# A change to a kernel

A Trainium2 kernel in raw Bass. Each change is traced through the code before it is run; then its result is given, and at the end why.

## The inputs

From the reference program:

~~~python
kernel_name = 'mk_gnn_resnorm_d1_gnn_r8_15c3ff'
~~~

The reference program's inputs, by name, type and shape:

~~~text
x: float32 [1250, 768]
src: int32 [41250]
dst: int32 [41250]
edge_weight1: float32 [41250, 1]
L0_gnn_W_ah: float32 [768, 768]
L0_gnn_b_ah: float32 [768]
L0_gnn_W0: float32 [768, 768]
L0_gnn_a_src0: float32 [4, 192]
L0_gnn_a_dst0: float32 [4, 192]
L0_gnn_b0: float32 [768]
L0_gnn_W1: float32 [768, 768]
L0_gnn_a_src1: float32 [4, 192]
L0_gnn_a_dst1: float32 [4, 192]
L0_gnn_b1: float32 [768]
L0_gnn_W2: float32 [768, 768]
L0_gnn_a_src2: float32 [4, 192]
L0_gnn_a_dst2: float32 [4, 192]
L0_gnn_b2: float32 [768]
L0_gnn_W_out: float32 [2304, 768]
L0_gnn_b_out: float32 [768]
~~~

## The kernel

This version passes the check below. Parts that the changes do not touch are left out, as marked.

~~~python
from contextlib import ExitStack
import concourse.bass as bass
from concourse import mybir
N, D = 1250, 768
LAYERS, HEADS = 3, 4
C = D // HEADS
EDGES = 41250
SLOPE = 0.2
EPS = 1e-05
PT = 125
NT = N // PT
KP = 128
KT = D // KP
LH = LAYERS * HEADS
CK = 3
CHUNKS = EDGES // (PT * CK)
FIELD = 7
DSLOTS = 4
SPARE = 8
AHEAD = CHUNKS + SPARE
BANK = 512
COLS = [(c, min(BANK, N - c)) for c in range(0, N, BANK)]
GROUPS = [(g, min(4, NT - g)) for g in range(0, NT, 4)]
HALF = D // 2
HW = C + 1
PAIRS = LH // 2
DEFER = LH - 2
TAKEN = 2 * NT // (PAIRS - 2)
SOME = (TAKEN + 1) // 2
PARTS = 2 * LAYERS
HI_FIRST = 3
HEAD_START = 3
FEAT = 6
EARLY = 1
U_AT = 2
PK = 2 * C // KP
OK = LAYERS * KT
PSLOTS = 4
XSLOTS = 2
VSLOTS = 5
NOBODY = -3.0e38
HUGE = 1.0e30
def gnn_program(nc, x, src, dst, W_ah, b_ah, W_all, a_all, b_all, W_out, b_out, out):
    f32, f32r, f16, bf16, i32 = mybir.dt.float32, mybir.dt.float32r, mybir.dt.float16, mybir.dt.bfloat16, mybir.dt.int32
    ALU, ACT, AX = mybir.AluOpType, mybir.ActivationFunctionType, mybir.AxisListType
    ds = bass.ds
    h_dram = nc.dram_tensor("h_dram", (N, LH, C), f32).ap()
    as_dram = nc.dram_tensor("as_dram", (LH, N), f32).ap()
    u_dram = nc.dram_tensor("u_dram", (2 * LH, N), f32).ap()
    xs_dram = nc.dram_tensor("xs_dram", (NT, KP, OK, PT), f32).ap()
    with ExitStack() as ctx:
        def sb(name, shape, dt=f32):
            return ctx.enter_context(nc.sbuf_tensor(name, shape, dt))
        def sem(name):
            return ctx.enter_context(nc.semaphore(name))
        at = {}
        def region(name, words):
            at[name] = -(-nc.sbuf_base // 32) * 32
            return sb(name, [128, words])
        R_CNT = region("R_CNT", NT * N + 4)
        R_CNTT = region("R_CNTT", NT * N + 4)
        R_SMALL = region("R_SMALL", 4072)
        R_HOUT = region("R_HOUT", 2 * D)
        R_X1 = region("R_X1", 7592)
        R_W = region("R_W", OK * D)
        assert at["R_SMALL"] == at["R_CNTT"] + 4 * (NT * N + 4)
        def up8(words):
            return -(-words // 8) * 8
        def rounded(name, region, start, shape):
            return nc.alloc_sbuf_tensor_at(name, [128, *shape], f32r, offset=at[region] + 4 * start)
        def view(region, start, rows, shape, dt=f32):
            size = 1
            for s in shape:
                size *= s
            words = size * (2 if dt in (f16, bf16) else 4) // 4
            v = region[0:rows, start:start + words]
            if dt != f32:
                v = v.bitcast(dt)
            names = "abcd"[:len(shape)]
            if len(shape) > 1:
                v = v.rearrange(f"p ({' '.join(names)}) -> p {' '.join(names)}",
                                **dict(zip(names[1:], shape[1:])))
            return v, start + words
        cnt, _ = view(R_CNT, 0, PT, (NT, N))
        cntT, _ = view(R_CNTT, 0, PT, (NT, N))
        e_int, o = view(R_X1, 0, CHUNKS, (2, CK, PT), i32)
# ... lines 87 to 91 left out
        chunkno, o_dist = view(R_X1, o, CHUNKS, (2,))
        x1T, _ = view(R_X1, 0, KP, (KT, N))
        xin, _ = view(R_CNTT, 0, PT, (NT, D))
        Wv, o = view(R_SMALL, 0, KP, (VSLOTS, D))
        Wa, _ = view(R_SMALL, o, KP, (2, C), bf16)
        W_ah_sb, o = view(R_W, 0, KP, (KT, D))
        xT, _ = view(R_W, o, KP, (KT, N))
        Wo_sb, _ = view(R_W, 0, KP, (OK, D))
        src1h, o = view(R_SMALL, 0, PT, (CK, N), f16)
        dst1h, o = view(R_SMALL, o, PT, (2, CK, 128), f16)
        diag, o = view(R_SMALL, o, PT, (2 * N - PT + 1,), f16)
        nodes, _ = view(R_SMALL, o, PT, (N,), f16)
        dist, _ = view(R_X1, o_dist, PT, (DSLOTS, CK, PT))
        mask, o = view(R_W, 0, PT, (NT, N), bf16)
        asB, o_slot = view(R_W, o, PT, (2, N))
        masked, _ = view(R_SMALL, KT * HALF, PT, (2, N), bf16)
        z, _ = view(R_SMALL, KT * HALF + N, PT, (2, NT, LH))
        uT, _ = view(R_SMALL, KT * HALF, 2 * LH, (N,))
        x1_hi = rounded("x1_hi", "R_CNT", 0, (KT, N))
        x1_lo = rounded("x1_lo", "R_X1", 0, (KT, N))
        w_raw, _ = view(R_SMALL, 0, KP, (KT, HALF))
        wb = up8(o_slot)
        Wl_hi = [rounded("Wl_hi0", "R_CNT", up8(KT * N), (KT, HALF)), rounded("Wl_hi1", "R_W", wb, (KT, HALF))]
        Wl_lo = [rounded("Wl_lo0", "R_CNT", up8(KT * N) + KT * HALF, (KT, HALF)),
                 rounded("Wl_lo1", "R_W", wb + KT * HALF, (KT, HALF))]
        uB1, o = view(R_CNT, 0, PT, (2, N))
        prob, o = view(R_CNT, o, PT, (PSLOTS, N))
        uB0, o = view(R_CNT, o, PT, (2, N))
        uB = [uB0, uB1]
        expo, _ = view(R_CNT, o, PT, (XSLOTS, N))
        hB, _ = view(R_SMALL, 0, PT, (2, NT, HW))
        masked2, o2 = view(R_W, o_slot, PT, (TAKEN, N), bf16)
        z2, o2 = view(R_W, o2, PT, (2, NT, LH))
        amax_late, _ = view(R_W, o2 + N, PT, (NT,))
        uT2, _ = view(R_W, o2, 2 * LH, (N,))
        att, o = view(R_X1, 0, PT, (NT, 2 * C))
        xsT, _ = view(R_X1, o, KP, (PK, N))
        Wo_hi = rounded("Wo_hi", "R_CNTT", 0, (OK, D))
        Wo_lo = rounded("Wo_lo", "R_W", 0, (OK, D))
        xs_first, _ = view(R_CNT, KT * N, KP, (OK, PT))
        xs_raw = [view(R_CNT, KT * N + OK * PT, KP, (OK, PT))[0], view(R_CNT, 0, KP, (OK, PT))[0]]
        xs_hi = [rounded("xs_hi0", "R_X1", 0, (OK, PT)), rounded("xs_hi1", "R_CNT", up8(2 * N), (OK, PT))]
        xs_lo = [rounded("xs_lo0", "R_X1", up8(OK * PT), (OK, PT)), rounded("xs_lo1", "R_CNT", up8(2 * N) + up8(OK * PT), (OK, PT))]
        early = OK - PK
        xres, _ = view(R_HOUT, 0, PT, (2, D))
        yt, o = view(R_SMALL, OK * D - NT * N - 4, PT, (2, D))
        boB, _ = view(R_SMALL, o, PT, (D,))
        yo, _ = view(R_X1, 2 * up8(OK * PT), PT, (2, D))
        h_outs, _ = view(R_HOUT, 0, 128, (2, D))
        h_out = h_outs[0:PT]
        aB = h_outs
        ident = sb("ident", [128, 128])
        ident16 = diag[:, N - PT:N]
        zero16 = diag[:, 0:PT]
        before = sb("before", [NT, NT])
        u_place = sb("u_place", [128, NT * 2 * LH])
        u = u_place[0:PT].rearrange("p (t h) -> p t h", t=NT)
        V = u_place[:, 0:KT * 2 * LH].rearrange("p (k h) -> p k h", k=KT)
# ... lines 150 to 166 left out
        ps = ctx.enter_context(nc.psum_tensor("ps", [128, 8 * BANK], f32))
        bank = lambda b: ps[:, b * BANK:(b + 1) * BANK]
        def out_at(q, t):
            return t * 256 + (3 * BANK if q == 1 and t >= 4 else 0)
        OWN_FIRST = list(range(4, NT)) + list(range(4))
        names = """edges_in x_in wah_in small_in consts_made edges_f edgesT_ps edgesT_sb reach_sb reachT_ps
            ab_sb rows_ps table_sb xT_ps xT_even xT_odd dst_ready dist_done onehot_ready onehot_free acc_ready acc_free
            v_made x1_ps x1_sb asad_ps asadT_sb as_stored
            cntT_ps cntT_sb masked_done max_made mask_ready scores_ready b_pair_sb uT_ps uT_sb u_stored
            x1_hi x1_lo x1_used late_as_in late_moved w_in w_hi w_lo h_ps h_sb x_ready exp_done p_ready p_used hB_ones
            rsum_sb rinv_sb out_evac attT_ps attT_sb xs_stored xs_free u_used wo_in
            first_in late_hi late_lo bo_in wo_hi wo_used wo_lo xs_hi xs_lo res_used y_ps y_sum stat_done std_done yo_ready chain pchain amax_done""".split()
        S = {n: sem(n) for n in names}
        asB_in = [sem("asB_in0"), sem("asB_in1")]
        h_stored = [sem("h_stored0"), sem("h_stored1")]
        uB_in = [sem("uB_in0"), sem("uB_in1")]
        hB_in = [sem("hB_in0"), sem("hB_in1")]
        xs_in = [sem("xs_in0"), sem("xs_in1")]
        res_in = [sem("res_in0"), sem("res_in1")]
        a_in = [sem(f"a_in{l}") for l in range(LAYERS)]
        wv_in = [sem(f"wv_in{i}") for i in range(VSLOTS)]
        out_stored = [sem("out_stored0"), sem("out_stored1")]
        block = ctx.enter_context(nc.Block())
        def chunks_of(eng, b):
            v = eng.value_load(table[0:1, ds(b, 1)], min_val=SPARE << 2 * FIELD,
                               max_val=(AHEAD + CHUNKS * NT + 1 << 2 * FIELD) - 1)
            n = 1 << FIELD
            return eng.snap(v % n), eng.snap(v // n % n), eng.snap(v // (n * n))
        @block.sync
        def _(sp):
# ... lines 197 to 202 left out
            sp.wait_ge(S["acc_ready"], NT)
            for l in range(LAYERS):
                if l > 0:
                    sp.wait_ge(S["v_made"], 2 * HEADS * KT * l)
# ... lines 207 to 213 left out
            def load_w(n):
                if n > 0:
                    sp.wait_ge(S["w_lo"], n)
                sp.dma_start(w_raw, W_all[n // 2].rearrange("(k p) f -> p k f", p=KP)
                             [:, :, n % 2 * HALF:(n % 2 + 1) * HALF]).then_inc(S["w_in"], 16)
            def load_as(hh):
                if hh >= 2:
                    sp.wait_ge(S["max_made"], NT * (hh - 1))
                sp.dma_start(asB[:, hh % 2], as_dram[hh:hh + 1].broadcast_to((PT, N))).then_inc(asB_in[hh % 2], 16)
            def load_late_as(p):
                sp.dma_start(asB[:, 0], as_dram[ds(DEFER + p // 2, 1)].broadcast_to((PT, N))).then_inc(S["late_as_in"], 16)
            sp.wait_ge(S["v_made"], 2 * HEADS * KT * LAYERS)
            load_w(0)
            sp.wait_ge(S["x1_ps"], KT)
# ... lines 228 to 234 left out
            for hh in range(2, DEFER):
                load_as(hh)
                if hh % 2 and 2 + hh // 2 < PARTS:
                    load_w(2 + hh // 2)
            sp.wait_ge(S["uT_sb"], len(GROUPS))
# ... lines 240 to 242 left out
            def load_u(p, q):
                sp.dma_start(uB[q], uu[ds(2 * p + q, 1)].broadcast_to((PT, 2, N))).then_inc(uB_in[q], 16)
            def load_h(p, q):
                sp.dma_start(hB[:, q, :, 0:C].rearrange("n t (o c) -> n t o c", o=1), h_dram.rearrange("(t n) h c -> n t h c", n=PT)[:, :, ds(2 * p + q, 1)]
                             ).then_inc(hB_in[q], 16)
            sp.wait_ge(S["h_ps"], NT * (PARTS - 1))
            load_u(0, 0)
            load_late_as(0)
            sp.wait_ge(h_stored[0], 16 * (NT // 2 + 1))
            sp.wait_ge(h_stored[1], 16 * (NT // 2 + 1))
            sp.wait_ge(S["hB_ones"], 1)
            for q in range(2):
                load_h(0, q)
            sp.wait_ge(S["h_ps"], NT * PARTS)
            load_u(0, 1)
            sp.wait_ge(h_stored[0], 16 * (LAYERS * NT // 2 + 1))
            sp.wait_ge(h_stored[1], 16 * (LAYERS * NT // 2 + 1))
            def load_pair(p):
                for q in range(2):
                    sp.wait_ge(S["u_used"], 2 * p + q - 1)
                    load_u(p, q)
                    sp.wait_ge(S["p_used"], PSLOTS + NT * (2 * p + q - 1))
                    load_h(p, q)
            with sp.Fori(1, PAIRS - 2) as p:
                load_pair(p)
                sp.wait_ge(S["max_made"], NT * DEFER + TAKEN * p)
                load_late_as(p)
            load_pair(PAIRS - 2)
            sp.wait_ge(S["uT_sb"], 2 * len(GROUPS))
            for w in range(2):
                rows = slice(w * LH + DEFER, (w + 1) * LH)
                sp.dma_start(u_dram[rows], uT2[rows]).then_inc(S["u_stored"], 16)
            sp.wait_ge(S["u_stored"], 16 * 3)
            load_pair(PAIRS - 1)
            sp.wait_ge(S["xs_stored"], 16 * PK * (PAIRS - 1))
            sp.wait_ge(S["u_used"], LH - 1)
            sp.dma_start(xs_first[:, 0:early], xs_dram[0, :, 0:early]).then_inc(S["first_in"], 16)
            sp.wait_ge(S["u_used"], LH)
            sp.dma_start(xs_raw[1][:, 0:early], xs_dram[1, :, 0:early]).then_inc(xs_in[1], 16)
            def load_xs(t):
                if t >= 3:
                    sp.wait_ge(S["xs_hi"], t - 2)
                    sp.wait_ge(S["xs_lo"], t - 2)
                sp.dma_start(xs_raw[t % 2], xs_dram[t]).then_inc(xs_in[t % 2], 16)
            def load_res(t):
                if t >= 2:
                    sp.wait_ge(S["res_used"], t - 1)
                sp.dma_start(xres[:, t % 2], x[t * PT:(t + 1) * PT]).then_inc(res_in[t % 2], 16)
            def store(t):
                sp.wait_ge(S["yo_ready"], t + 1)
                sp.dma_start(out[t * PT:(t + 1) * PT], yo[:, t % 2]).then_inc(out_stored[t % 2], 16)
            for t in range(2):
                load_res(t)
            sp.wait_ge(S["p_used"], PSLOTS + LH * NT)
            sp.dma_start(boB, b_out.broadcast_to((PT, D))).then_inc(S["bo_in"], 16)
            sp.wait_ge(S["xs_stored"], 16 * PK * PAIRS)
            load_xs(2)
            for t in range(3, NT):
                load_xs(t)
                load_res(t - 1)
                store(t - 3)
            load_res(NT - 1)
            for t in range(NT - 3, NT):
                store(t)
            sp.wait_ge(out_stored[0], 16 * (NT // 2))
            sp.wait_ge(out_stored[1], 16 * (NT // 2))
        @block.gpsimd
        def _(pool):
            n = [0]
            def link(ins):
                n[0] += 1
                ins.then_inc(S["pchain"], 1)
                pool.wait_ge(S["pchain"], n[0])
            link(nc.gpsimd.memset(ident[:], 0.0))
            link(nc.gpsimd.affine_select(out=ident[:], in_=ident[:], compare_op=ALU.not_equal, fill=1.0,
                                         base=0, pattern=[[-1, 128]], channel_multiplier=1))
            link(nc.gpsimd.memset(before[:], 1.0))
            link(nc.gpsimd.affine_select(out=before[:], in_=before[:], compare_op=ALU.is_gt, fill=0.0,
                                         base=0, pattern=[[1, NT]], channel_multiplier=-1))
            link(nc.gpsimd.memset(diag, 0.0))
# ... lines 323 to 334 left out
            pool.wait_ge(S["w_lo"], PARTS)
            nc.gpsimd.memset(hB[:, :, :, C:HW], 1.0).then_inc(S["hB_ones"], 1)
            def store_pair(p):
                for k in range(PK):
                    pool.wait_ge(S["attT_sb"], 9 * p + 3 * k + 4)
                    pool.dma_start(xs_dram.rearrange("t p k n -> p k t n")[:, ds(PK * p + k, 1)],
                                   xsT[:, k].rearrange("p (o t n) -> p o t n", o=1, n=PT)).then_inc(S["xs_stored"], 16)
                pool.wait_ge(S["xs_stored"], 16 * PK * (p + 1))
                pool.sem_inc(S["xs_free"], 1)
# ... lines 344 to 352 left out
        def _(act):
# ... lines 354 to 356 left out
            def distances(b, c, g):
                act.wait_ge(S["dst_ready"], g + 1)
                act.wait_ge(S["edgesT_sb"], 2)
                for k in range(CK):
                    nc.scalar.activation(dist[:, ds(g % DSLOTS, 1), k], nodes[:, ds(b * PT, PT)].rearrange("p (o n) -> p o n", o=1),
                                         ACT.Abs, bias=edgeT[:, 0, k, ds(c, 1)], scale=-1.0).then_inc(S["dist_done"], 1)
# ... lines 363 to 375 left out
            def counts_out(b2, half):
                act.wait_ge(S["acc_ready"], 2 * b2 + half + 1)
                nc.scalar.copy(cnt[:, ds(2 * b2 + half, 1)],
                               ps[0:PT, half * 3 * BANK:half * 3 * BANK + N].rearrange("p (o n) -> p o n", o=1)
                               ).then_inc(S["acc_free"], 1)
            act.sem_inc(S["dist_done"], CK * AHEAD)
# ... lines 382 to 394 left out
            for step in range(KT * KT):
# ... lines 396 to 400 left out
                if step % KT == KT - 1:
                    m = step // KT
                    act.wait_ge(S["x1_ps"], m + 1)
                    o = (m % 2) * 3 * BANK
                    nc.scalar.activation(x1T[:, m], ps[:, o:o + N], ACT.Relu, bias=b_ah_sb[:, m:m + 1]
                                         ).then_inc(S["x1_sb"], 1)
            def round_w(n, slot):
                act.wait_ge(S["w_in"], 16 * n + 16)
                nc.scalar.copy(Wl_hi[slot][:], w_raw).then_inc(S["w_hi"], 1)
            act.wait_ge(S["mask_ready"], NT - KT)
            round_w(0, 0)
            act.wait_ge(S["x1_sb"], KT)
            for m in range(KT):
                act.wait_ge(S["mask_ready"], NT - KT + m + 1)
                nc.scalar.copy(x1_hi[:, m], x1T[:, m]).then_inc(S["x1_hi"], 1)
            act.wait_ge(S["v_made"], 2 * HEADS * KT * LAYERS)
            act.wait_ge(S["x1_used"], KT)
            nc.scalar.copy(asadT, ps[0:2 * LH, 0:N]).then_inc(S["asadT_sb"], 1)
            act.wait_ge(S["as_stored"], 16)
            act.wait_ge(S["asad_ps"], 1)
            act.sem_inc(h_stored[0], 16)
            act.sem_inc(h_stored[1], 16)
            def shifts_out(first, place):
                for i, (g, w) in enumerate(GROUPS):
                    act.wait_ge(S["uT_ps"], first + i + 1)
                    nc.scalar.copy(place[:, g * PT:(g + w) * PT], bank(5 + i)[0:2 * LH, 0:w * PT]).then_inc(S["uT_sb"], 1)
            def h_part(l, c, last):
                for t in range(NT):
                    i, slot = 5 * c + t // 2, (5 * c + t // 2) % 2
                    act.wait_ge(S["h_ps"], NT * (2 * l + c) + t + 1)
                    if t % 2 == 0:
                        act.wait_ge(h_stored[slot], 16 * (NT // 2 * l + i // 2 + 1))
                    nc.scalar.copy(h_out[:, slot, t % 2 * HALF:(t % 2 + 1) * HALF],
                                   bank((2 * c + t) % 4)[0:PT, 0:HALF]).then_inc(S["h_sb"], 1)
                    if t % 2:
                        act.wait_ge(S["h_sb"], NT * (2 * l + c) + t + 5)
                        act.dma_start(h_dram.rearrange("(t p) (m h) c -> p t m (h c)", p=PT, h=2)
                                      [:, t - 1:t + 1, ds(2 * l + c, 1)],
                                      h_out[:, slot].rearrange("p (t o f) -> p t o f", t=2, o=1)
                                      ).then_inc(h_stored[slot], 16)
                    if t == 0 and not (last and c == 1):
                        round_w(2 * l + c + 1, 1 - c)
                    if t == U_AT and last and c == 1:
                        shifts_out(0, uT)
            def exp_tile(p, r):
                p, r = p + r // (2 * NT), r % (2 * NT)
                n = 2 * NT * p + r
                act.wait_ge(S["x_ready"], n + 1)
                act.wait_ge(S["p_used"], n + 1)
                act.wait_ge(S["scores_ready"], 1)
                nc.scalar.activation(prob[:, r % PSLOTS], expo[:, r % XSLOTS], ACT.Exp,
                                     bias=s02[:, r % NT, ds(2 * p + r // NT, 1)]).then_inc(S["exp_done"], 1)
            act.sem_inc(S["exp_done"], XSLOTS)
            act.sem_inc(S["out_evac"], NT + 1)
            act.sem_inc(S["attT_sb"], 1)
            with act.Fori(0, LAYERS - 1) as l:
                for c in range(2):
                    h_part(l, c, False)
            for c in range(2):
                h_part(LAYERS - 1, c, True)
            def head_out(p, q):
                act.wait_ge(S["rinv_sb"], 2 * p + q + 1)
                if q == 0:
                    act.wait_ge(S["attT_ps"], 9 * p + 1)
                for t in range(NT):
                    o = out_at(q, t)
                    nc.scalar.activation(att[:, t, q * C:(q + 1) * C], ps[0:PT, o:o + C], ACT.Copy,
                                         scale=rinv[:, q, t:t + 1]).then_inc(S["out_evac"], 1)
            def features(p, k):
                if k == 0:
                    act.wait_ge(S["xs_free"], p + 1)
                    nc.scalar.copy(b_pair[:], b_all_sb[:, ds(PK * p, PK)]).then_inc(S["b_pair_sb"], 1)
                    act.wait_ge(S["b_pair_sb"], p + 1)
                for i, (g, w) in enumerate(GROUPS):
                    act.wait_ge(S["attT_ps"], 9 * p + 3 * k + i + 2)
                    nc.scalar.activation(xsT[:, k, g * PT:(g + w) * PT], bank(5 + i)[:, 0:w * PT], ACT.Relu,
                                         bias=b_pair[:, k:k + 1]).then_inc(S["attT_sb"], 1)
            def pair(p, last, shifts_here=False):
                for r in range(NT, 2 * NT if last else 3 * NT):
                    exp_tile(p, r)
                    if shifts_here and r == NT:
                        shifts_out(len(GROUPS), uT2)
                    if r == NT + EARLY:
                        head_out(p, 0)
                    if r == 2 * NT + EARLY:
                        head_out(p, 1)
                    if not last and r >= 3 * NT - PK:
                        features(p, r - (3 * NT - PK))
                if last:
                    act.wait_ge(S["p_ready"], LH * NT)
                    act.wait_ge(S["wo_in"], 16)
                    for k in range(HI_FIRST):
                        round_wo(k)
                    head_out(p, 1)
                    for k in range(PK):
                        features(p, k)
            def round_wo(k):
                nc.scalar.copy(Wo_hi[:, k], Wo_sb[:, k]).then_inc(S["wo_hi"], 1)
            for r in range(NT):
                exp_tile(0, r)
            with act.Fori(0, PAIRS - 2) as p:
                pair(p, False)
            pair(PAIRS - 2, False, shifts_here=True)
            pair(PAIRS - 1, True)
            act.wait_ge(xs_in[1], 16)
            act.wait_ge(S["p_used"], PSLOTS + LH * NT)
            nc.scalar.copy(xs_hi[1][:, 0:early], xs_raw[1][:, 0:early]).then_inc(S["xs_hi"], 1)
            act.wait_ge(S["attT_sb"], 9 * PAIRS + 1)
            nc.scalar.copy(xs_hi[1][:, early:OK], xsT[:, :, PT:2 * PT]).then_inc(S["late_hi"], 1)
            for k in range(HI_FIRST, OK):
                round_wo(k)
            for t in range(NT):
                if 2 <= t + 1 < NT:
                    act.wait_ge(S["y_ps"], t)
                    if t == 1:
                        act.wait_ge(S["late_lo"], 1)
                    act.wait_ge(xs_in[(t + 1) % 2], 16 * ((t + 2) // 2 if t % 2 == 0 else (t + 1) // 2))
                    nc.scalar.copy(xs_hi[(t + 1) % 2][:], xs_raw[(t + 1) % 2]).then_inc(S["xs_hi"], 1)
                act.wait_ge(S["stat_done"], t + 1)
                nc.scalar.activation(rstd[:, t % 2, 0:1], mv[:, t % 2, 1:2], ACT.Sqrt, bias=epsc[:, 0:1]).then_inc(S["std_done"], 1)
        @block.vector
        def _(dve):
            n = [0]
            def link(ins):
                n[0] += 1
                ins.then_inc(S["chain"], 1)
                dve.wait_ge(S["chain"], n[0])
# ... lines 528 to 533 left out
            dve.wait_ge(S["consts_made"], 1)
            link(nc.vector.tensor_scalar(reach[:, 0], blkpos[:, 1], span[:, 0:1], None, ALU.is_ge))
            link(nc.vector.tensor_scalar(reach[:, 1], blkpos[:, 0], span[:, 1:2], None, ALU.is_le))
            link(nc.vector.tensor_tensor(reach[:, 0], reach[:, 0], reach[:, 1], ALU.mult))
            link(nc.vector.tensor_scalar(reach[:, 2], reach[:, 0], chunkno[:, 0:1], None, ALU.mult))
            nc.vector.tensor_scalar(reach[:, 3], reach[:, 0], chunkno[:, 1:2], None, ALU.mult).then_inc(S["reach_sb"], 1)
            nc.vector.memset(edgeT[:, 0, :, CHUNKS:CHUNKS + 2], -1.0)
            for which in range(2):
# ... lines 542 to 545 left out
            link(nc.vector.tensor_reduce(ab[:, 0:2], bank(2)[0:NT, 0:256].rearrange("p (w c) -> p w c", w=2)[:, :, 0:CHUNKS],
                                         axis=AX.X, op=ALU.max))
            link(nc.vector.tensor_scalar(ab[:, 0:1], ab[:, 0:1], 1.0, None, ALU.max))
            link(nc.vector.tensor_scalar(ab[:, 2:3], ab[:, 0:1], -1.0, CHUNKS + 1.0, ALU.mult, ALU.add))
            link(nc.vector.tensor_tensor(ab[:, 1:2], ab[:, 1:2], ab[:, 2:3], ALU.max))
            link(nc.vector.tensor_tensor(ab[:, 2:3], ab[:, 0:1], ab[:, 1:2], ALU.add))
            nc.vector.tensor_scalar(ab[:, 2:3], ab[:, 2:3], -float(CHUNKS), None, ALU.add).then_inc(S["ab_sb"], 1)
            dve.wait_ge(S["rows_ps"], 1)
            nc.vector.tensor_scalar(row[0:1, 0], bank(3)[0:1, 0:NT], -1.0, float(CHUNKS), ALU.mult, ALU.add)
            nc.vector.tensor_copy(row[0:1, 1], bank(3)[0:1, NT:2 * NT])
            link(nc.vector.tensor_scalar(row[0:1, 2], bank(3)[0:1, 2 * NT:3 * NT], float(SPARE), None, ALU.add))
            link(nc.vector.tensor_scalar(row[0:1, 1], row[0:1, 1], FIELD, None, ALU.logical_shift_left))
            link(nc.vector.tensor_scalar(row[0:1, 2], row[0:1, 2], 2 * FIELD, None, ALU.logical_shift_left))
            link(nc.vector.tensor_tensor(row[0:1, 0], row[0:1, 0], row[0:1, 1], ALU.bitwise_or))
            link(nc.vector.tensor_tensor(table[0:1], row[0:1, 0], row[0:1, 2], ALU.bitwise_or))
            dve.sem_inc(S["table_sb"], 1)
            dve.sem_inc(S["onehot_ready"], CK * AHEAD)
            with dve.Fori(0, NT) as b:
                first, end, ahead = chunks_of(dve, b)
                with dve.Fori(first, end) as c:
                    g = ahead + c
                    for k in range(CK):
                        dve.wait_ge(S["onehot_free"], CK * g + k + 1)
                        nc.vector.tensor_scalar(src1h[:, k], nodes, edgeT[:, 1, k, ds(c, 1)], None,
                                                ALU.is_equal).then_inc(S["onehot_ready"], 1)
            for i in range(1, KT * len(GROUPS), 2):
                k, (g, w) = i // len(GROUPS), GROUPS[i % len(GROUPS)]
                dve.wait_ge(S["xT_ps"], i + 1)
                nc.vector.tensor_copy(xT[:, k, g * PT:(g + w) * PT], bank(4 + i % 4)[:, 0:w * PT]).then_inc(S["xT_odd"], 1)
            for l in range(LAYERS):
                dve.wait_ge(a_in[l], 16)
                for k in range(KT):
# ... lines 578 to 594 left out
            def rest_w(n):
                dve.wait_ge(S["w_hi"], n + 1)
                nc.vector.tensor_tensor(Wl_lo[n % 2][:], w_raw, Wl_hi[n % 2][:].bitcast(f32), ALU.subtract
                                        ).then_inc(S["w_lo"], 1)
# ... lines 599 to 605 left out
            link(nc.vector.tensor_copy(asad[:], bank(7)[0:PT, 0:NT * 2 * LH].rearrange("p (t h) -> p t h", t=NT)))
            nc.vector.tensor_scalar(s08[:], asad[:, :, 0:LH], 1.0 - SLOPE, None, ALU.mult)
            link(nc.vector.tensor_scalar(s02[:], asad[:, :, 0:LH], SLOPE, None, ALU.mult))
            dve.sem_inc(S["scores_ready"], 1)
            dve.wait_ge(S["mask_ready"], NT)
            dve.wait_ge(S["v_made"], 2 * HEADS * KT * LAYERS)
            rest_w(1)
            for hh in range(DEFER):
                dve.wait_ge(asB_in[hh % 2], 16 * (hh // 2 + 1))
                if hh % 2 == 0 and 0 < hh // 2 < PARTS - 1:
                    rest_w(hh // 2 + 1)
                for b in range(NT):
# ... lines 618 to 623 left out
            def shifts(h0, h1, z):
                ad = asad[:, :, LH + h0:LH + h1]
                z0, z1 = z[:, 0, :, 0:h1 - h0], z[:, 1, :, 0:h1 - h0]
                dve.wait_ge(S["max_made"], NT * h1)
                link(nc.vector.tensor_tensor(z0, amax[:, :, h0:h1], ad, ALU.add))
                link(nc.vector.tensor_scalar(z1, z0, SLOPE, None, ALU.mult))
                link(nc.vector.tensor_tensor(z0, z0, z1, ALU.max))
                link(nc.vector.tensor_scalar(z1, ad, SLOPE, None, ALU.mult))
                link(nc.vector.tensor_tensor(u[:, :, h0:h1], ad, z0, ALU.subtract))
                link(nc.vector.tensor_tensor(u[:, :, LH + h0:LH + h1], z1, z0, ALU.subtract))
                dve.sem_inc(S["amax_done"], 1)
            for w in range(2):
                link(nc.vector.memset(u[:, :, w * LH + DEFER:(w + 1) * LH], 0.0))
            shifts(0, DEFER, z)
            def exponent_tile(p, r):
                p, r = p + r // (2 * NT), r % (2 * NT)
                n = 2 * NT * p + r
                q = r // NT
                if r % NT == 0:
                    dve.wait_ge(uB_in[q], 16 * p + 16)
                dve.wait_ge(S["exp_done"], n + 1)
                nc.vector.scalar_tensor_tensor(out=expo[:, r % XSLOTS], in0=uB[q][:, 0],
                                               scalar=s08[:, r % NT, ds(2 * p + q, 1)], in1=uB[q][:, 1],
                                               op0=ALU.add, op1=ALU.max).then_inc(S["x_ready"], 1)
                if r % NT == NT - 1:
                    dve.wait_ge(S["x_ready"], n + 1)
                    dve.sem_inc(S["u_used"], 1)
            def weight_tile(p, r):
                p, r = p + r // (2 * NT), r % (2 * NT)
                dve.wait_ge(S["exp_done"], 2 * NT * p + r + XSLOTS + 1)
                nc.vector.scalar_tensor_tensor(out=prob[:, r % PSLOTS], in0=prob[:, r % PSLOTS], scalar=HUGE,
                                               in1=cntT[:, r % NT], op0=ALU.min, op1=ALU.mult
                                               ).then_inc(S["p_ready"], 1)
            def invert(p, q):
                dve.wait_ge(S["p_used"], 2 * NT * p + NT * (q + 1) + PSLOTS)
                dve.wait_ge(S["out_evac"], NT * (2 * p + q + 1) + 1)
                for t0, t1 in ((0, 4), (4, NT)):
                    o = out_at(q, t0)
                    ins = nc.vector.tensor_scalar(rsum[:, q, t0:t1], ps[0:PT, o:o + (t1 - t0) * 256]
                                                  .rearrange("p (t w) -> p t w", w=256)[:, :, C], 1e-16, None, ALU.add)
                ins.then_inc(S["rsum_sb"], 1)
                dve.wait_ge(S["rsum_sb"], 2 * p + q + 1)
                nc.vector.reciprocal(rinv[:, q], rsum[:, q]).then_inc(S["rinv_sb"], 1)
            def late_ready(pp, e):
                dve.wait_ge(S["late_as_in"], 16 * (2 * pp + e) + 16)
                dve.wait_ge(S["late_moved"], pp + 1)
                dve.wait_ge(S["max_made"], NT * (DEFER + pp) + e * TAKEN)
            def late_max(pp, e, j):
                b = e * TAKEN + j
                nc.vector.tensor_tensor_reduce(out=masked2[:, j], in0=mask[:, b], in1=asB[:, 0], scale=1.0,
                                               scalar=NOBODY, op0=ALU.add, op1=ALU.max,
                                               accum_out=amax_late[:, b:b + 1]).then_inc(S["max_made"], 1)
            def late_move(pp):
                dve.wait_ge(S["max_made"], NT * (DEFER + pp) + NT)
                nc.vector.tensor_copy(amax[:, :, ds(DEFER + pp, 1)].rearrange("p t o -> p (t o)"), amax_late
                                      ).then_inc(S["late_moved"], 1)
            def pair(p, last, late=None):
                for r in range(EARLY + 1, (2 * NT if last else 2 * NT + EARLY + 1)):
                    if late is not None and r == NT:
                        late_ready(*late)
                    if not (last and r + XSLOTS >= 2 * NT):
                        exponent_tile(p, r + XSLOTS)
                    weight_tile(p, r)
                    if r == NT + EARLY:
                        if late is not None:
                            for j in range(SOME):
                                late_max(*late, j)
                        invert(p, 0)
                if late is not None:
                    for j in range(SOME, TAKEN):
                        late_max(*late, j)
                invert(p, 1)
                if late is not None and late[1] == 1:
                    late_move(late[0])
            for r in range(XSLOTS):
                exponent_tile(0, r)
            for r in range(EARLY + 1):
                exponent_tile(0, r + XSLOTS)
                weight_tile(0, r)
            dve.wait_ge(S["h_ps"], NT * PARTS)
            dve.sem_inc(S["late_moved"], 1)
            with dve.Fori(0, (PAIRS - 2) // 2) as pp:
                for e in range(2):
                    pair(2 * pp + e, False, late=(pp, e))
            dve.wait_ge(S["late_moved"], 3)
            shifts(DEFER, LH, z2)
            pair(PAIRS - 2, False)
            pair(PAIRS - 1, True)
            def rest_wo(k):
                dve.wait_ge(S["wo_hi"], k + 1)
                dve.wait_ge(S["wo_used"], k + 1)
                nc.vector.tensor_tensor(Wo_lo[:, k], Wo_sb[:, k], Wo_hi[:, k].bitcast(f32), ALU.subtract
                                        ).then_inc(S["wo_lo"], 1)
            def rest_xs(t):
                dve.wait_ge(S["xs_hi"], t)
                nc.vector.tensor_tensor(xs_lo[t % 2][:], xs_raw[t % 2], xs_hi[t % 2][:].bitcast(f32), ALU.subtract
                                        ).then_inc(S["xs_lo"], 1)
# ... lines 721 to 732 left out
            for t in range(NT):
# ... lines 734 to 736 left out
                dve.wait_ge(S["y_ps"], t + 1)
                y_ps = ps[0:PT, (1 - i) * 2 * BANK:(2 - i) * 2 * BANK].rearrange("p (c f) -> p c f", c=2)[:, :, 0:HALF]
                ins = nc.vector.tensor_tensor(yt[:, i].rearrange("p (c f) -> p c f", c=2), y_ps,
                                              boB.rearrange("p (c f) -> p c f", c=2), ALU.add)
# ... lines 741 to 757 left out
        def _(pe):
            mm = nc.tensor.matmul
            pe.wait_ge(S["consts_made"], 1)
            pe.wait_ge(S["edges_f"], 1)
# ... lines 762 to 771 left out
            pe.wait_ge(S["ab_sb"], 1)
            mm(bank(3)[0:1, 0:NT], ab[:, 0:1], ident[0:NT, 0:NT], start=True, stop=True)
            mm(bank(3)[0:1, NT:2 * NT], ab[:, 1:2], ident[0:NT, 0:NT], start=True, stop=True)
            mm(bank(3)[0:1, 2 * NT:3 * NT], ab[:, 2:3], before[:], start=True, stop=False)
            mm(bank(3)[0:1, 2 * NT:3 * NT], ab[:, 0:1], ident[0:NT, 0:NT], start=False, stop=True).then_inc(S["rows_ps"], 1)
            pe.wait_ge(S["table_sb"], 1)
            pe.wait_ge(S["edgesT_sb"], 2)
            pe.sem_inc(S["onehot_free"], CK * AHEAD + CK)
            pe.sem_inc(S["acc_free"], 2)
            with pe.Fori(0, NT // 2) as b2:
                for half in range(2):
                    b = 2 * b2 + half
                    acc = ps[0:PT, half * 3 * BANK:half * 3 * BANK + N]
                    first, end, ahead = chunks_of(pe, b)
                    pe.wait_ge(S["acc_free"], b + 1)
                    for o, w in COLS:
                        mm(acc[:, o:o + w], ident16, diag[:, ds((N - PT) - b * PT + o, w)], start=True, stop=False,
                           skip_group_check=True)
                    with pe.Fori(first, end) as c:
                        g = ahead + c
                        pe.wait_ge(S["dst_ready"], g + 1 + DSLOTS)
                        for k in range(CK):
                            pe.wait_ge(S["onehot_ready"], CK * g + k + 1)
                            for o, w in COLS:
                                ins = mm(acc[:, o:o + w],
                                         dst1h[:, ds(g % 2, 1), k, 0:PT].rearrange("p o n -> p (o n)"),
                                         src1h[:, k, o:o + w], start=False, stop=False, skip_group_check=True)
                            ins.then_inc(S["onehot_free"], 1)
                    for o, w in COLS:
                        ins = mm(acc[:, o:o + 2], zero16, diag[:, 0:2], start=False, stop=True,
                                 skip_group_check=True)
                    ins.then_inc(S["acc_ready"], 1)
# ... lines 804 to 816 left out
            for m in range(KT):
                if m >= 2:
                    pe.wait_ge(S["x1_sb"], m - 1)
                for k in range(KT):
                    for o, w in COLS:
                        oo = (m % 2) * 3 * BANK + o
                        ins = mm(ps[:, oo:oo + w], W_ah_sb[:, k, m * KP:(m + 1) * KP], xT[:, k, o:o + w],
                                 start=(k == 0), stop=(k == KT - 1))
                    if k == KT - 1:
# ... lines 826 to 835 left out
            pe.wait_ge(S["x1_sb"], KT)
            pe.wait_ge(S["v_made"], 2 * HEADS * KT * LAYERS)
            for k in range(KT):
                for o, w in COLS:
                    ins = mm(ps[0:2 * LH, o:o + w], V[:, k], x1T[:, k, o:o + w], start=(k == 0), stop=(k == KT - 1))
                ins.then_inc(S["x1_used"], 1)
            pe.wait_ge(S["cntT_sb"], NT * len(GROUPS))
# ... lines 843 to 847 left out
            pe.sem_inc(S["h_sb"], 4)
            pe.sem_inc(S["p_used"], PSLOTS)
            pe.wait_ge(S["x1_hi"], KT)
            pe.wait_ge(S["x1_lo"], KT)
            def h_part(l, c, last):
                pe.wait_ge(S["w_hi"], 2 * l + c + 1)
                pe.wait_ge(S["w_lo"], 2 * l + c + 1)
                for t in range(NT):
                    pe.wait_ge(S["h_sb"], NT * (2 * l + c) + t + 1)
                    for k in range(KT):
                        for n, (xx, ww) in enumerate(((x1_hi, Wl_hi), (x1_hi, Wl_lo), (x1_lo, Wl_hi))):
                            ins = mm(bank((2 * c + t) % 4)[0:PT, 0:HALF], xx[:, k, t * PT:(t + 1) * PT], ww[c][:, k],
                                     start=(k == 0 and n == 0), stop=(k == KT - 1 and n == 2))
                    ins.then_inc(S["h_ps"], 1)
                    if t == U_AT and last and c == 1:
                        shifts(1)
            def shifts(count):
                pe.wait_ge(S["amax_done"], count)
                for i, (g, w) in enumerate(GROUPS):
                    for tt in range(w):
                        ins = nc.tensor.transpose(bank(5 + i)[0:2 * LH, tt * PT:(tt + 1) * PT], u[:, g + tt],
                                                  ident[0:PT, 0:PT])
                    ins.then_inc(S["uT_ps"], 1)
            with pe.Fori(0, LAYERS - 1) as l:
                for c in range(2):
                    h_part(l, c, False)
            for c in range(2):
                h_part(LAYERS - 1, c, True)
            pe.wait_ge(S["uT_sb"], len(GROUPS))
            pe.wait_ge(S["h_sb"], 4 + PARTS * NT)
            pe.sem_inc(S["attT_ps"], 1)
            def tile(p, r):
                p, r = p + r // (2 * NT), r % (2 * NT)
                q, j = r // NT, r % NT
                if j == 0:
                    pe.wait_ge(hB_in[q], 16 * p + 16)
                pe.wait_ge(S["p_ready"], 2 * NT * p + r + 1)
                for t in OWN_FIRST:
                    if j == 0 and t == 4:
                        pe.wait_ge(S["out_evac"], NT * (2 * p + q) + 1)
                        if q == 1:
                            pe.wait_ge(S["attT_sb"], 9 * p + 1)
                    if j == 0 and t in (0, 2):
                        pe.wait_ge(S["out_evac"], NT * (2 * p + q) + t + 3)
                    o = out_at(q, t)
                    ins = mm(ps[0:PT, o:o + HW], prob[:, r % PSLOTS, t * PT:(t + 1) * PT], hB[:, q, j],
                             start=(j == 0 and t % 2 == 0), stop=(j == NT - 1), skip_group_check=True)
                ins.then_inc(S["p_used"], 1)
            def features(p, k):
                if k == 0:
                    pe.wait_ge(S["out_evac"], NT * (2 * p + 3) + 1)
                for i, (g, w) in enumerate(GROUPS):
                    if k > 0:
                        pe.wait_ge(S["attT_sb"], 9 * p + 3 * (k - 1) + i + 2)
                    else:
                        pe.wait_ge(S["attT_sb"], 9 * p + 1)
                    for t in range(w):
                        ins = nc.tensor.transpose(bank(5 + i)[:, t * PT:(t + 1) * PT],
                                                  att[:, g + t, k * KP:(k + 1) * KP], ident[0:PT, 0:PT])
                    ins.then_inc(S["attT_ps"], 1)
            def pair(p, last, shifts_here=False):
                for r in range(FEAT, 2 * NT if last else 2 * NT + FEAT):
                    if shifts_here and r == NT:
                        pe.wait_ge(S["uT_sb"], 2 * len(GROUPS))
                    tile(p, r)
                    if r >= 2 * NT + FEAT - PK:
                        features(p, r - (2 * NT + FEAT - PK))
            for r in range(FEAT):
                tile(0, r)
            with pe.Fori(0, PAIRS - 2) as p:
                pair(p, False)
            pe.wait_ge(S["attT_sb"], 9 * (PAIRS - 2) + 1)
# ... lines 920 to 925 left out
            for k in range(OK):
# ... lines 927 to 931 left out
                for c in range(2):
                    o = (2 + c) * BANK
                    ins = mm(ps[0:PT, o:o + HALF], xs_first[:, k] if k < early else xsT[:, k - early, 0:PT], Wo_sb[:, k, c * HALF:(c + 1) * HALF],
                             start=(k == 0), stop=(k == OK - 1))
                ins.then_inc(S["wo_used"], 1)
            pe.wait_ge(S["wo_used"], OK)
            pe.sem_inc(S["y_ps"], 1)
            for t in range(1, NT):
# ... lines 940 to 944 left out
                for k in range(OK):
# ... lines 946 to 950 left out
                    for c in range(2):
                        o = ((1 - i) * 2 + c) * BANK
                        half = slice(c * HALF, (c + 1) * HALF)
                        for n, (xx, ww) in enumerate(((xs_hi, Wo_hi), (xs_hi, Wo_lo), (xs_lo, Wo_hi))):
                            ins = mm(ps[0:PT, o:o + HALF], xx[i][:, k], ww[:, k, half],
                                     start=(k == 0 and n == 0), stop=(k == OK - 1 and n == 2))
                ins.then_inc(S["y_ps"], 1)
_OUT = (N, D)
def kernel(**inputs):
# ... lines 960 to 964 left out
    arrays = {
        "x": i["x"], "src": i["src"], "dst": i["dst"],
        "W_ah": i[p + "W_ah"],
        "b_ah": i[p + "b_ah"].reshape(KT, KP).T,
        "W_all": np.stack([i[f"{p}W{l}"] for l in range(LAYERS)]),
        "a_all": np.stack([np.stack([i[f"{p}a_src{l}"].reshape(D), i[f"{p}a_dst{l}"].reshape(D)])
                           for l in range(LAYERS)]),
        "b_all": np.stack([i[f"{p}b{l}"] for l in range(LAYERS)]).reshape(OK, KP).T,
        "W_out": i[p + "W_out"],
        "b_out": i[p + "b_out"].reshape(1, D),
# ... lines 975 to 977 left out
    args = [nc.dram_tensor(k, v.shape, mybir.dt.from_np(v.dtype), kind="ExternalInput").ap()
            for k, v in arrays.items()]
    args.append(nc.dram_tensor("out_0", _OUT, mybir.dt.float32, kind="ExternalOutput").ap())
# ... lines 981 to 984 left out
~~~

## The check

Each version is built for the chip and then run in the instruction-level simulator with its race detector on. The run must end, and the outputs must be finite and agree with the reference within bounds. A version can fail by a data race, a semaphore race, a deadlock, NaN or inf, wrong values, a read of memory that it has not written, or a refusal by the build. The simulator fills memory that was never written with NaN and refuses most reads of bytes that still belong to an earlier tile.

## Change 1, to the kernel above

~~~diff
--- before.py
+++ after.py
@@ -26,16 +26,16 @@
 PAIRS = LH // 2
 DEFER = LH - 2
 TAKEN = 2 * NT // (PAIRS - 2)
-SOME = (TAKEN + 1) // 2
+LATE_AT = (4, 7, 10, 14, 17)
 PARTS = 2 * LAYERS
 HI_FIRST = 3
 HEAD_START = 3
 FEAT = 6
-EARLY = 1
+EARLY = 2
 U_AT = 2
 PK = 2 * C // KP
 OK = LAYERS * KT
-PSLOTS = 4
+PSLOTS = 5
 XSLOTS = 2
 VSLOTS = 5
 NOBODY = -3.0e38
@@ -115,7 +115,8 @@
         Wl_lo = [rounded("Wl_lo0", "R_CNT", up8(KT * N) + KT * HALF, (KT, HALF)),
                  rounded("Wl_lo1", "R_W", wb + KT * HALF, (KT, HALF))]
         uB1, o = view(R_CNT, 0, PT, (2, N))
-        prob, o = view(R_CNT, o, PT, (PSLOTS, N))
+        prob4, o = view(R_CNT, o, PT, (PSLOTS - 1, N))
+        prob = [prob4[:, i] for i in range(PSLOTS - 1)] + [view(R_HOUT, 0, PT, (N,))[0]]
         uB0, o = view(R_CNT, o, PT, (2, N))
         uB = [uB0, uB1]
         expo, _ = view(R_CNT, o, PT, (XSLOTS, N))
@@ -291,9 +292,9 @@
             def store(t):
                 sp.wait_ge(S["yo_ready"], t + 1)
                 sp.dma_start(out[t * PT:(t + 1) * PT], yo[:, t % 2]).then_inc(out_stored[t % 2], 16)
+            sp.wait_ge(S["p_used"], PSLOTS + LH * NT)
             for t in range(2):
                 load_res(t)
-            sp.wait_ge(S["p_used"], PSLOTS + LH * NT)
             sp.dma_start(boB, b_out.broadcast_to((PT, D))).then_inc(S["bo_in"], 16)
             sp.wait_ge(S["xs_stored"], 16 * PK * PAIRS)
             load_xs(2)
@@ -448,7 +449,7 @@
                 act.wait_ge(S["x_ready"], n + 1)
                 act.wait_ge(S["p_used"], n + 1)
                 act.wait_ge(S["scores_ready"], 1)
-                nc.scalar.activation(prob[:, r % PSLOTS], expo[:, r % XSLOTS], ACT.Exp,
+                nc.scalar.activation(prob[r % PSLOTS], expo[:, r % XSLOTS], ACT.Exp,
                                      bias=s02[:, r % NT, ds(2 * p + r // NT, 1)]).then_inc(S["exp_done"], 1)
             act.sem_inc(S["exp_done"], XSLOTS)
             act.sem_inc(S["out_evac"], NT + 1)
@@ -651,7 +652,7 @@
             def weight_tile(p, r):
                 p, r = p + r // (2 * NT), r % (2 * NT)
                 dve.wait_ge(S["exp_done"], 2 * NT * p + r + XSLOTS + 1)
-                nc.vector.scalar_tensor_tensor(out=prob[:, r % PSLOTS], in0=prob[:, r % PSLOTS], scalar=HUGE,
+                nc.vector.scalar_tensor_tensor(out=prob[r % PSLOTS], in0=prob[r % PSLOTS], scalar=HUGE,
                                                in1=cntT[:, r % NT], op0=ALU.min, op1=ALU.mult
                                                ).then_inc(S["p_ready"], 1)
             def invert(p, q):
@@ -679,19 +680,16 @@
                                       ).then_inc(S["late_moved"], 1)
             def pair(p, last, late=None):
                 for r in range(EARLY + 1, (2 * NT if last else 2 * NT + EARLY + 1)):
-                    if late is not None and r == NT:
+                    if late is not None and r == EARLY + 1:
                         late_ready(*late)
                     if not (last and r + XSLOTS >= 2 * NT):
                         exponent_tile(p, r + XSLOTS)
                     weight_tile(p, r)
+                    for j in range(TAKEN):
+                        if late is not None and LATE_AT[j] == r:
+                            late_max(*late, j)
                     if r == NT + EARLY:
-                        if late is not None:
-                            for j in range(SOME):
-                                late_max(*late, j)
                         invert(p, 0)
-                if late is not None:
-                    for j in range(SOME, TAKEN):
-                        late_max(*late, j)
                 invert(p, 1)
                 if late is not None and late[1] == 1:
                     late_move(late[0])
@@ -890,7 +888,7 @@
                     if j == 0 and t in (0, 2):
                         pe.wait_ge(S["out_evac"], NT * (2 * p + q) + t + 3)
                     o = out_at(q, t)
-                    ins = mm(ps[0:PT, o:o + HW], prob[:, r % PSLOTS, t * PT:(t + 1) * PT], hB[:, q, j],
+                    ins = mm(ps[0:PT, o:o + HW], prob[r % PSLOTS][:, t * PT:(t + 1) * PT], hB[:, q, j],
                              start=(j == 0 and t % 2 == 0), stop=(j == NT - 1), skip_group_check=True)
                 ins.then_inc(S["p_used"], 1)
             def features(p, k):
~~~

### Trace

1. The diff, hunk by hunk.
- Constants: `SOME` is removed, `LATE_AT = (4, 7, 10, 14, 17)` is added, `EARLY` goes 1 to 2, `PSLOTS` 4 to 5.
- `prob`: becomes a list. Four slots stay in R_CNT as `prob4`, and the fifth is words 0..1249 of R_HOUT, rows 0..124.
- Sync: the `p_used` wait moves ahead of `load_res(0)` and `load_res(1)`, which write `xres` in R_HOUT.
- Scalar, vector and tensor engines: `prob[:, r % PSLOTS]` becomes `prob[r % PSLOTS]`.
- Vector `pair`: `late_ready` moves from r = 10 to r = 3, and the five `late_max` calls spread over r = 4, 7, 10, 14, 17.

2. Constants. NT = 10, LH = 12, PAIRS = 6, DEFER = 10, TAKEN = 20 // 4 = 5, so `LATE_AT` has one entry per j. A pair has 20 tiles and 20 % 5 = 0, so slot numbers stay fixed across the runtime loop. `SOME` has no printed use left.

3. Space. `prob4` takes (4, 1250) words, as the old `prob` did, so `uB0` at 7500 and `expo` at 10000 do not move. R_HOUT has 1536 words and the new slot takes 1250. Nothing grows. Operands: the new slot is fp32 SBUF at partition 0, written by ScalarE, read and written by VectorE and read by TensorE. `[:, t * PT:(t + 1) * PT]` on the 2-D view gives 125 columns. All are legal, and in0, in1 and out start in one quadrant.

4. Slot recycling. Can Exp n overwrite a slot still in use? `pe.sem_inc(S["p_used"], PSLOTS)` gives 5, and Exp n waits `p_used >= n + 1`, so n = 5 needs tile 0 finished on TensorE; n = 24 needs 25, hence tile 19. The five-slot ring is right in itself. The other uses of the constant (`PSLOTS + NT * (2 * p + q - 1)`, `invert`, `PSLOTS + LH * NT`) carry the same offset. Closed by `act.wait_ge(S["p_used"], n + 1)`.

5. EARLY = 2: can the engines block each other? Vector runs tiles 0..2 first, with exponents up to tile 4, then r = 3..22. At r = 12 it computes exponent 14, which needs `exp_done >= 15`, that is 2 + 13 exponentials. Scalar does Exp 12 before `head_out(p, 0)`, so 13 are done. `invert(0, 0)` needs `p_used >= 15`, tiles 0..9. TensorE tile 10 then stops at `out_evac >= 13` until `head_out` has run; Scalar needs only `p_used >= 13` for Exp 12. No cycle. At r = 22, Exp 22 needs 23 where 25 is available. `features(p, 0)` on TensorE follows tile 23 and Scalar's follows Exp 27, which needs `p_used >= 28`, tile 22. In the last pair Vector ends at r = 19 and `invert(p, 0)` still runs at 12. No deadlock here.

6. The late maxima. Does `late_ready` at r = 3 of pair 1 wait for something behind it? It needs `late_as_in >= 32`, so `load_late_as(1)`. Sync issues that after `load_pair(1)`, whose last wait is `p_used >= 25`, tiles 0..19 of pair 0; those weights come before Vector enters pair(1). It also needs `max_made >= 105`, and pair 0's five late maxima are done by r = 17. Next, does `masked2` at R_W word `o_slot` overwrite `Wl_hi1`, still read by the h matmuls? `dve.wait_ge(S["h_ps"], NT * PARTS)` precedes the loop, so all 60 groups have finished. The next asB load waits `max_made`, and `late_move` waits the full ten. Closed.

7. `load_res`. `xres` shares R_HOUT with the fifth slot. The moved wait asks for `p_used >= 5 + 120`, when every weight tile has been read by its matmuls. Those matmuls follow the exponentials and the vector rewrites. Closed by `sp.wait_ge(S["p_used"], PSLOTS + LH * NT)`.

8. The other end of R_HOUT: who uses it before the first Exp into slot 4? `h_out = h_outs[0:PT]` lies in R_HOUT, two slots of 768 words. `h_part` copies PSUM into `h_out[:, slot, ...]` and then runs `act.dma_start(h_dram..., h_out[:, slot]...).then_inc(h_stored[slot], 16)`. Words 0..1249 cover slot 0 completely and words 768..1249 of slot 1. In the last call (l = 2, c = 1) i runs 5..9: t = 7 stores slot 0 (i = 8), t = 9 stores slot 1 (i = 9).

9. Which stores has Scalar waited for? At t = 6 it waits `h_stored[0] >= 16 * (10 + 4 + 1)` = 240, and at t = 8 `h_stored[1] >= 240`. Each semaphore begins with 16 from `act.sem_inc`, and each slot gets 15 stores, final value 256. So 240 proves 14 stores per slot. The fifteenth store of each slot, issued after these waits, is not waited for by Scalar anywhere in the printed code that follows.

10. Can another wait order Exp 4 after those two stores? Scalar issues the store at t = 9 and goes to `for r in range(NT): exp_tile(0, r)`. Exp 4 writes `prob[4]` under three waits.
- `p_used >= 5` is met by TensorE's initial 5 alone.
- `scores_ready >= 1` dates from before the h phase.
- `x_ready >= 5` comes from Vector's exponent 4, which needs `uB_in[0] >= 16` and `exp_done >= 5`. `load_u(0, 0)` follows Sync's waits up to `h_ps >= 50`, none of them on `h_stored`, and `exp_done` comes from Scalar itself.
None contains `h_stored`.

11. Does Sync's own wait help? `sp.wait_ge(h_stored[0], 16 * (LAYERS * NT // 2 + 1))` asks for 256, the right count, but it stands after `load_u(0, 1)` and gates only `load_pair(1)` onward. Exp 4 is a head-0 tile and needs only `uB0`, loaded earlier. Even the `hB` loads of pair 0 wait for 96 only. Before the change this sufficed, since no `prob` slot was in R_HOUT and `xres` was loaded after Sync's wait for 256.

12. Does program order on the scalar queue cover it? The Trainium skill's DMA page says DMA data moves on separate engines and that the completion semaphore is the ordering a kernel author has; issuing a DMA does not mean its source has been read. Four exponentials of 1250 elements come between the issue and Exp 4, about 1.3 µs each by the ScalarE page's rate, so the store may well have landed by then. That is time, not an order. The read of `h_out` and the write of `prob[4]` on the same bytes stay unordered.

13. Weighing. Slot recycling, the early shift, the late maxima and the final `xres` load all close. What stays open is the first write to the fifth slot against the last two stores out of `h_out`: no printed wait on Scalar or in the chain of its semaphores includes the last `h_stored` increments. If the overlap happened, `h_dram` would take exponentials as layer-2 features, but the spacing makes wrong values less likely than a report by the race detector. The left-out lines do not lie between `h_part` and Exp 4. The forecast is a data race in R_HOUT between the last h stores and Exp 4; the remaining doubt is that the actual timing keeps the two apart.

Verdict before the run: it fails with a data race (chance of passing: 17 in 100).

### Result

The version failed with a data race.

~~~text
RaceCondition: Single-core race (core 0)
WRITE(R_HOUT) without proper synchronization with prior op READ(R_HOUT) that updates h_stored0 to 256, but this WRITE only waited on h_stored0 >= 240. The prior op is SDMA packets on HWDGE queue of Activation (qActDynamicHW) engines 0,1,2,3,4 (#28 on engine 0).
Prior Instruction I-1495 : ACT DMACopy wait:S[h_sb]>=62 out=[dt.float32@h_dram_set+1729920:[[2304, 125], [288000, 2], [1, 384]]] in=[dt.float32@R_HOUT_set:[[1536, 125], [384, 2], [1, 384]]] queue=qActDynamicHW mode=Copy oob_is_err=True cce_op=AluOpType.bypass single_packet=False ant_dge_precooked=True  update:S[h_stored0]+=16
Current Instruction I-1522 : ACT Activation wait:S[scores_ready]>=1 out=[dt.float32@R_HOUT_set:[[1536, 125], [1, 1250]]] in=[dt.float32@R_CNT_set+10000:[[12504, 125], [1, 1250]], dt.float32@s02_set+48:[[120, 125], [1, 1]], 1, 0] func=ActivationFunctionType.Exp  update:S[exp_done]++1
~~~

## Trying a fix

Steps 8 to 12 found this fault. I-1495 is the store of slot 0 at t = 7, raising `h_stored0` to 256; I-1522 is Exp 4, writing 1250 words of R_HOUT with only 240 waited for. Slot 1's last store overlaps words 768 to 1249, so Scalar must wait for 256 on both semaphores.

~~~diff
--- before.py
+++ after.py
@@ -499,4 +499,7 @@
                 nc.scalar.copy(Wo_hi[:, k], Wo_sb[:, k]).then_inc(S["wo_hi"], 1)
             for r in range(NT):
+                if r == PSLOTS - 1:
+                    act.wait_ge(h_stored[0], 16 * (LAYERS * NT // 2 + 1))
+                    act.wait_ge(h_stored[1], 16 * (LAYERS * NT // 2 + 1))
                 exp_tile(0, r)
             with act.Fori(0, PAIRS - 2) as p:
~~~

Each semaphore ends at 16 + 15 * 16 = 256, so both waits count every store before Exp 4 writes R_HOUT. Both last stores are issued before Exp 0 and depend on no exponential, so the waits cannot close a cycle. Later writers of the slot follow through `exp_done` and `p_used`. No space changes. The remaining risk is a fault hidden behind the first report, in the moved late maxima or the new `EARLY`; the recount of their waits found none. Chance of passing: 90 in 100.

The patched version passed the check.

The pass confirms that waiting for 256 on both semaphores orders the last stores before Exp 4; the slot 1 wait was not tested alone, and the patched version was not run on a chip. The patch cures the fault and keeps the change, giving up only overlap of those stores with Exp 4 onward. "Scalar must wait" is too strong: waits in the chain of `x_ready` would order them too. No other printed place needs mending.

## Why change 1 failed

Issuing a DMA does not yet let a compute engine overwrite its source; a wait, its own or one in its chain of waits, that contains the DMA's full completion increment does, and here neither last store had one before Exp 4; the Trainium skill's DMA page makes that increment the guarantee, and the chip has the same missing order. Whether the two accesses would overlap in time on a chip was not tested. Before the change every `prob` slot lay in R_CNT, so no exponential wrote R_HOUT and Exp 4 needed no such wait.

The trace in hindsight. The forecast was right. Steps 8 to 10 decided it: the overlap, 240 against 256, and the three waits of Exp 4. The message settles step 13's doubt whether timing would hide the pair: the checker reports missing order. It names only `h_stored0`; the slot 1 store has the same gap by the code.

Step 9 holds for Scalar's own waits on `h_stored`: none printed after t = 8 asks for 256. Step 13's "no printed wait on Scalar or in the chain of its semaphores" holds up to Exp 4 but not for all later code: Exp 20 waits `x_ready >= 21`, whose exponent needs the `uB_in[0]` load of `load_pair(1)`, behind Sync's wait for 256, so the stores are covered indirectly, but only after Exp 4.

Step 6's `late_as_in >= 32`, `max_made >= 105` and step 5's 23 against 25 recount correctly, and the patched version's pass agrees with them.

To carry over. When a ring buffer gains a slot in a region that earlier DMA stores read from, check that the slot's first writer is ordered after the completion of every store whose bytes it overwrites (a wait for the full completion count, its own or one in its chain of waits, does that), not merely after the count that the last reuse of the buffer asked for.
